# A change to a kernel

A Trainium2 kernel in Tile for eight cores. Each change is traced through the code before it is run; then its result is given, and at the end why.

## The reference

~~~python
import numpy as np
import jax
import jax.numpy as jnp
def _softmax(x, axis=-1):
    return jax.nn.softmax(x, axis=axis)
def _gelu(x):
    return jax.nn.gelu(x, approximate=True)
def _silu(x):
    return jax.nn.silu(x)
def _sigmoid(x):
    return jax.nn.sigmoid(x)
def _layernorm(x, axis=-1, eps=1e-05):
    m = jnp.mean(x, axis=axis, keepdims=True)
    v = jnp.var(x, axis=axis, keepdims=True)
    return (x - m) / jnp.sqrt(v + eps)
def _scatter_add(tgt, idx, src, axis=0):
    return tgt.at[idx].add(src)
def _segment_sum(src, seg, n):
    return jax.ops.segment_sum(src, seg, n)
kernel_name = 'mk_adj_resnorm_d1_adj_r2_9131c3'
def setup_float32(seed: int=0):
    np.random.seed(seed)
    _w = jnp.asarray
    def _rec_inputs():
        import jax
        import jax.numpy as jnp
        _gk = jax.random.key(0)
        x = -0.0005963 + 1.001 * jax.random.normal(jax.random.fold_in(_gk, 1), (2048, 256), jnp.float32)
        _a = jax.random.bernoulli(jax.random.fold_in(_gk, 2), 0.00390625, (2048, 2048))
        _af = _a.astype(jnp.float32)
        adj = _af
        return (x, adj)
    x, adj = _rec_inputs()
    def _L0_gnn_setup():
        import jax, jax.numpy as jnp
        import numpy as np
        N = 3072
        D_IN = 256
        D_OUT = 256
        DENSITY = 0.005
        key = jax.random.key(0)
        ks = jax.random.split(key, 12)
        x = jax.random.normal(ks[0], (N, D_IN), dtype=jnp.float32)
        adj_a = (jax.random.uniform(ks[1], (N, N)) < DENSITY).astype(jnp.float32)
        adj_b = (jax.random.uniform(ks[2], (N, N)) < DENSITY).astype(jnp.float32)
        W_sa = jax.random.normal(ks[3], (D_IN, D_OUT), dtype=jnp.float32) * (1.414 / np.sqrt(D_IN + D_OUT))
        a_sa = jax.random.normal(ks[4], (1, 2 * D_OUT), dtype=jnp.float32) * (1.414 / np.sqrt(1 + 2 * D_OUT))
        stdv = 1.0 / np.sqrt(D_OUT)
        W_gcnb = jax.random.uniform(ks[5], (D_IN, D_OUT), minval=-stdv, maxval=stdv, dtype=jnp.float32)
        b_gcnb = jax.random.uniform(ks[6], (D_OUT,), minval=-stdv, maxval=stdv, dtype=jnp.float32)
        s = 1.0 / np.sqrt(2 * D_IN)
        Wa = jax.random.uniform(ks[7], (1, 2 * D_IN), minval=-s, maxval=s, dtype=jnp.float32)
        ba = jax.random.uniform(ks[8], (1,), minval=-s, maxval=s, dtype=jnp.float32)
        Wb = jax.random.uniform(ks[9], (1, 2 * D_IN), minval=-s, maxval=s, dtype=jnp.float32)
        bb = jax.random.uniform(ks[10], (1,), minval=-s, maxval=s, dtype=jnp.float32)
        return {'x': x, 'adj_a': adj_a, 'adj_b': adj_b, 'W_sa': W_sa, 'a_sa': a_sa, 'W_gcnb': W_gcnb, 'b_gcnb': b_gcnb, 'Wa': Wa, 'ba': ba, 'Wb': Wb, 'bb': bb}
    _L0_gnn_all = _L0_gnn_setup()
    _L0_gnn_in = {k: v for k, v in _L0_gnn_all.items() if k in ('W_sa', 'a_sa', 'W_gcnb', 'b_gcnb', 'Wa', 'ba', 'Wb', 'bb')}
    del _L0_gnn_all
    return {'x': x, 'adj': adj, 'L0_gnn_W_sa': _L0_gnn_in['W_sa'], 'L0_gnn_a_sa': _L0_gnn_in['a_sa'], 'L0_gnn_W_gcnb': _L0_gnn_in['W_gcnb'], 'L0_gnn_b_gcnb': _L0_gnn_in['b_gcnb'], 'L0_gnn_Wa': _L0_gnn_in['Wa'], 'L0_gnn_ba': _L0_gnn_in['ba'], 'L0_gnn_Wb': _L0_gnn_in['Wb'], 'L0_gnn_bb': _L0_gnn_in['bb']}
def reference_float32(x, adj, L0_gnn_W_sa, L0_gnn_a_sa, L0_gnn_W_gcnb, L0_gnn_b_gcnb, L0_gnn_Wa, L0_gnn_ba, L0_gnn_Wb, L0_gnn_bb):
    import jax
    import jax.numpy as jnp
    def _L0_gnn_ref(x, adj_a, adj_b, W_sa, a_sa, W_gcnb, b_gcnb, Wa, ba, Wb, bb):
        import jax, jax.numpy as jnp
        import numpy as np
        N = 3072
        D_IN = 256
        D_OUT = 256
        DENSITY = 0.005
        type_sum_a = adj_a @ x
        type_sum_b = adj_b @ x
        attn_a = jax.nn.sigmoid(jnp.concatenate([type_sum_a, x], axis=1) @ Wa.T + ba)
        attn_b = jax.nn.sigmoid(jnp.concatenate([type_sum_b, x], axis=1) @ Wb.T + bb)
        h = x @ W_sa
        Hd = h.shape[1]
        s_left = h @ a_sa[0, :Hd]
        s_right = h @ a_sa[0, Hd:]
        scores = s_left[:, None] + s_right[None, :]
        e = jnp.where(adj_a != 0, jnp.exp(-jax.nn.leaky_relu(scores, 0.01)), 0.0)
        attn = e / (jnp.sum(e, axis=1, keepdims=True) + 1e-05)
        x_a = attn @ h
        x_b = adj_b @ (x @ W_gcnb) + b_gcnb
        return jax.nn.sigmoid(attn_a * x_a + attn_b * x_b)
    x = _layernorm(x + _L0_gnn_ref(x, adj, adj, L0_gnn_W_sa, L0_gnn_a_sa, L0_gnn_W_gcnb, L0_gnn_b_gcnb, L0_gnn_Wa, L0_gnn_ba, L0_gnn_Wb, L0_gnn_bb), axis=-1)
    return x
_drawn_inputs = setup_float32
def setup_float32(seed=0):
    import zlib
    import numpy as np
    out = dict(_drawn_inputs(seed))
    spreads = {}
    factors = {'L0_gnn_a_sa': 2.762, 'L0_gnn_b_gcnb': 8.0, 'L0_gnn_Wa': 2.769}
    for name, (base, spread) in spreads.items():
        noise = np.random.default_rng([zlib.crc32(name.encode()), seed]).standard_normal(out[name].shape)
        drawn = base * np.exp(spread * noise) if base else spread * noise
        out[name] = jnp.asarray(drawn.astype(out[name].dtype))
    for name, factor in factors.items():
        out[name] = (out[name] * factor).astype(out[name].dtype)
    return out
def setup_inputs():
    return {k: jnp.asarray(v).astype(jnp.bfloat16) for k, v in setup_float32(0).items()}
def reference(**inputs):
    out = reference_float32(**{k: v.astype(jnp.float32) for k, v in inputs.items()})
    return jax.tree.map(lambda v: v.astype(jnp.bfloat16), out)
~~~

## The kernel

This version passes the check below.

~~~python
import concourse.bass as bass
import concourse.tile as tile
from concourse import mybir
from concourse.libnrt import PhysicalAddress, get_dma_mask_from_physical, logical_to_physical_core_id
from concourse.masks import make_identity
F32 = mybir.dt.float32
BF = mybir.dt.bfloat16
ALU = mybir.AluOpType
ACTF = mybir.ActivationFunctionType
ENG = mybir.EngineType
GROUPS = [list(range(8))]
GS = 258
HS = 258
def input_shard_spec():
    return {
        "adj": (("core_a", "core_b", "hbm"), None),
        "x": (("core_a", "core_b", "hbm"), None),
    }
def kernel(tc, ins, outs):
    nc = tc.nc
    x, adj = ins["x"], ins["adj"]
    W, a = ins["L0_gnn_W_sa"], ins["L0_gnn_a_sa"]
    Wg, bg = ins["L0_gnn_W_gcnb"], ins["L0_gnn_b_gcnb"]
    Wa, ba, Wb, bb = ins["L0_gnn_Wa"], ins["L0_gnn_ba"], ins["L0_gnn_Wb"], ins["L0_gnn_bb"]
    out = outs[0]
    with (
        tc.sbuf_pool(name="const", bufs=1) as cp,
        tc.sbuf_pool(name="work", bufs=2) as wp,
        tc.psum_pool(name="ps_tr", bufs=2) as ptr,
        tc.psum_pool(name="ps_acc", bufs=1) as pacc,
        tc.manual_schedule(engines={ENG.PE, ENG.SP, ENG.Activation, ENG.DVE, ENG.Pool}),
    ):
        xo = cp.tile([128, 2, 256], BF, name="xo")
        W_sb = cp.tile([128, 2, 256], BF, name="W_sb")
        Wg_sb = cp.tile([128, 2, 256], BF, name="Wg_sb")
        adj_sb = [[cp.tile([128, 1024], BF, name=f"adj{t}{g}") for g in range(2)] for t in range(2)]
        awrow = cp.tile([128, 128], BF, name="awrow")
        wbrow = cp.tile([128, 128], BF, name="wbrow")
        brow = cp.tile([128, 258], BF, name="brow")
        adj_v = adj.rearrange("(p t) (g j) -> t g p j", t=2, g=2)
        nc.vector.memset(awrow[:], 0.0)
        wu = cp.tile([128, 128], BF, name="wu")
        nc.vector.memset(wu[:], 0.0)
        nc.vector.memset(wbrow[:], 0.0)
        nc.vector.memset(brow[:], 0.0)
        nc.gpsimd.dma_start(out=awrow[0:4, :], in_=a.rearrange("o (h f) -> (o h) f", h=4))
        nc.gpsimd.dma_start(out=awrow[4:8, :], in_=Wa.rearrange("o (h f) -> (o h) f", h=4))
        nc.sync.dma_start(out=xo[:], in_=x.rearrange("(p t) d -> p t d", t=2))
        nc.sync.dma_start(out=W_sb[:], in_=W.rearrange("(k p) o -> p k o", p=128))
        nc.sync.dma_start(out=Wg_sb[:], in_=Wg.rearrange("(k p) o -> p k o", p=128))
        for t in range(2):
            for g in range(2):
                nc.sync.dma_start(out=adj_sb[t][g][:], in_=adj_v[t, g])
                if (t, g) == (0, 0):
                    nc.sync.dma_start(out=wbrow[0:4, :], in_=Wb.rearrange("o (h f) -> (o h) f", h=4))
        nc.sync.dma_start(out=brow[0:1, 0:256], in_=bg.rearrange("(o f) -> o f", o=1))
        nc.sync.dma_start(out=brow[0:1, 256:257], in_=ba.rearrange("(o f) -> o f", o=1))
        nc.sync.dma_start(out=brow[0:1, 257:258], in_=bb.rearrange("(o f) -> o f", o=1))
        mhalf = cp.tile([128, 1], F32, name="mhalf")
        nc.vector.memset(mhalf[:], -0.5)
        st = [cp.tile([128, 15], F32, name=f"st{t}") for t in range(2)]
        for t in range(2):
            nc.vector.memset(st[t][:, 12:14], 0.0)
            nc.vector.memset(st[t][:, 14:15], 256e-5)
        ones = cp.tile([128, 128], BF, name="ones")
        nc.vector.memset(ones[:], 1.0)
        ident = cp.tile([128, 128], BF, name="ident")
        make_identity(nc, ident[:])
        warm = cp.tile([128, 1], F32, name="warm")
        nc.scalar.activation(out=warm[:], in_=mhalf[:], func=ACTF.Exp)
        my_g = [cp.tile([128, GS], BF, name=f"my_g{t}") for t in range(2)]
        my_h = [cp.tile([128, HS], BF, name=f"my_h{t}") for t in range(2)]
        my_s = cp.tile([128, 2], F32, name="my_s")
        all_s = cp.tile([128, 8, 2], F32, name="all_s")
        all_g = [cp.tile([128, 8, GS], BF, name=f"all_g{t}") for t in range(2)]
        all_h = [cp.tile([128, 8, HS], BF, name=f"all_h{t}") for t in range(2)]
        y_all = [cp.tile([128, 8, 256], BF, name=f"y_all{t}") for t in range(2)]
        for t in range(2):
            nc.vector.memset(my_h[t][:, 256:HS], 0.0)
        wu_ps = pacc.tile([128, 128], F32, name="U0")
        def busy(n):
            for _ in range(n):
                nc.tensor.matmul(wu_ps[:], lhsT=wu[:], rhs=wu[:], start=True, stop=True)
        busy(19)
        with tc.collective(
            replica_groups=GROUPS,
            shared_outs=[t[:] for t in (all_s, *all_g, *all_h, *y_all)],
            sems=12,
        ) as cc:
            def spread(sem, every, mine, pattern="R p d -> S p R d"):
                inc = cc.remote_dma_broadcast_einops(every, mine, remote_sem=cc.sems[sem], repeat=pattern)
                cc.wait_inc(cc.sems[sem], inc, acquire=[every])
            def to_rank0(arm, early, finish, late):
                rank = arm.logical % 8
                chip = arm.logical - rank
                def phys(lg):
                    return logical_to_physical_core_id(lg, arm.node_id_4, trn_type="TRN2")
                root = phys(chip)
                def piece(t, rs, ps, sem):
                    if rank == 0:
                        senders = [r for r in range(rs.start, rs.stop) if r]
                        inc = sum(get_dma_mask_from_physical(phys(chip + r), root).bit_count() for r in senders)
                        if senders:
                            cc.wait_inc(cc.sems[sem], inc, acquire=[y_all[t][ps, senders[0] : rs.stop, :]])
                        (nc.sync if senders or t == 0 else nc.gpsimd).dma_start(
                            out=out.rearrange("(r p t) d -> t p r d", r=8, t=2)[t][ps, rs], in_=y_all[t][ps, rs, :])
                    elif rs.start <= rank < rs.stop:
                        pa = PhysicalAddress.from_phys(root, node_id=arm.node_id_4)
                        cc.remote_dma(
                            y_all[t][ps, rank, :], y_all[t][ps, 0, :], remote_sem=cc.sems[sem], pid=pa.pnc,
                            routing_id=pa.rid, dma_engine_mask=get_dma_mask_from_physical(arm.pa.phys, root))
                for p in early:
                    piece(*p)
                finish()
                for p in late:
                    piece(*p)
            xoT = [cp.tile([128, 2, 128], BF, name=f"xoT{k}") for k in range(2)]
            for k in range(2):
                ps = ptr.tile([128, 2, 128], BF, name="aT_ps")
                for t in range(2):
                    nc.tensor.transpose(ps[:, t, :], xo[:, t, k * 128 : (k + 1) * 128], ident[:])
                (nc.scalar.copy if k == 0 else nc.vector.tensor_copy)(out=xoT[k][:], in_=ps[:])
            WT = [pacc.tile([128, 2, 128], BF, name=n) for n in ("misc", "G1")]
            for h in range(2):
                for k in range(2):
                    nc.tensor.transpose(WT[h][:, k], W_sb[:, k, h * 128 : (h + 1) * 128], ident[:])
            awT = pacc.tile([128, 128], BF, name="tps")
            nc.tensor.transpose(awT[:], awrow[:], ident[:])
            WT_sb = [cp.tile([128, 2, 128], BF, name=f"WT_sb{h}") for h in range(2)]
            nc.vector.tensor_copy(out=WT_sb[0][:], in_=WT[0][:])
            nc.scalar.copy(out=WT_sb[1][:], in_=WT[1][:])
            aT_sb = cp.tile([128, 2, 2], BF, name="aT_sb")
            nc.vector.tensor_copy(out=aT_sb[:].rearrange("p l h -> p (l h)"), in_=awT[:, 0:4])
            cols = cp.tile([128, 2, 6], BF, name="cols")
            nc.vector.tensor_copy(out=cols[:, :, 2:6:2], in_=awT[:, 4:8].rearrange("p (h k) -> p k h", h=2))
            G = [pacc.tile([128, 260], F32, name=f"G{t}") for t in range(2)]
            U = [pacc.tile([128, 260], F32, name=f"U{t}") for t in range(2)]
            def own(ps, t, cols, first=True, ks=(0, 1)):
                for k in ks:
                    nc.tensor.matmul(ps, lhsT=xoT[k][:, t, :], rhs=cols[:, k, :],
                                     start=(first and k == 0), stop=(k == 1), skip_group_check=True)
            own(G[0][:, 0:256], 0, Wg_sb)
            nc.scalar.copy(out=my_g[0][:, 0:256], in_=G[0][:, 0:256])
            own(U[0][:, 0:256], 0, W_sb, ks=(0,))
            w_ps = pacc.tile([128, 2, 2], F32, name="misc")
            for k in range(2):
                for h in range(2):
                    nc.tensor.matmul(w_ps[:, k], lhsT=WT_sb[h][:, k], rhs=aT_sb[:, :, h],
                                     start=(k == 0 and h == 0), stop=(h == 1), skip_group_check=True)
            nc.vector.tensor_copy(out=cols[:, :, 0:2], in_=w_ps[:])
            wbT = pacc.tile([128, 128], BF, name="tps")
            nc.tensor.transpose(wbT[:], wbrow[:], ident[:])
            nc.vector.tensor_copy(out=cols[:, :, 3:6:2], in_=wbT[:, 0:4].rearrange("p (h k) -> p k h", h=2))
            wlB = cp.tile([128, 2, 128], BF, name="wlB")
            nc.vector.tensor_copy(out=wlB[:], in_=w_ps[:, :, 0:1].to_broadcast([128, 2, 128]))
            own(U[0][:, 0:256], 0, W_sb, ks=(1,))
            own(U[1][:, 0:256], 1, W_sb, ks=(0,))
            s_ps = ptr.tile([128, 2, 6], F32, name="aT_ps")
            for t in range(2):
                own(s_ps[:, t], t, cols, first=(t == 0))
            nc.vector.tensor_scalar(out=my_s[:], in0=s_ps[:, :, 1], scalar1=-0.99, scalar2=None, op0=ALU.mult)
            spread(7, all_s[:], my_s[:])
            for t in range(2):
                nc.vector.tensor_copy(out=my_g[t][:, 256:258], in_=s_ps[:, t, 2:4])
            sl = cp.tile([128, 2], F32, name="sl")
            nc.vector.tensor_copy(out=sl[:], in_=s_ps[:, :, 0])
            gb = cp.tile([128, 2, 2], F32, name="gb")
            nc.vector.tensor_scalar(out=gb[:, :, 0], in0=s_ps[:, :, 4], scalar1=-1.0, scalar2=None, op0=ALU.mult)
            nc.vector.tensor_scalar(out=gb[:, :, 1], in0=s_ps[:, :, 5], scalar1=0.5, scalar2=None, op0=ALU.mult)
            own(U[1][:, 0:256], 1, W_sb, ks=(1,))
            own(G[1][:, 0:256], 1, Wg_sb)
            q = cp.tile([128, 2, 1], F32, name="q")
            nc.scalar.activation(out=q[:, :, 0], in_=my_s[:], func=ACTF.Exp, scale=0.01 / 0.99)
            el = cp.tile([128, 2], F32, name="el")
            nc.scalar.activation(out=el[:], in_=sl[:], func=ACTF.Exp, scale=0.01)
            spread(0, all_g[0][:], my_g[0][:])
            nc.vector.tensor_scalar(out=my_h[0][:, 0:256], in0=U[0][:, 0:256], scalar1=q[:, 0], scalar2=None, op0=ALU.mult)
            nc.vector.tensor_copy(out=my_h[0][:, 256:257], in_=q[:, 0])
            nc.vector.tensor_copy(out=my_h[1][:, 256:257], in_=q[:, 1])
            nc.scalar.copy(out=my_g[1][:, 0:256], in_=G[1][:, 0:256])
            spread(1, all_g[1][:], my_g[1][:])
            nc.scalar.activation(out=my_h[1][:, 0:256], in_=U[1][:, 0:256], func=ACTF.Copy, scale=q[:, 1])
            for t in range(2):
                spread(2 + t, all_h[t][:], my_h[t][:])
            aT = [[cp.tile([128, 2, 4, 128], BF, name=f"aT{t}{g}") for g in range(2)] for t in range(2)]
            eT = [[cp.tile([128, 2, 4, 128], BF, name=f"eT{t}{g}") for g in range(2)] for t in range(2)]
            E1 = [cp.tile([128, 2, 4, 2, 128], BF, name=f"E{g}") for g in range(2)]
            def transposes(t, g):
                ps = (ptr if t == 0 else pacc).tile([128, 2, 4, 128], BF, name="aT_ps" if t == 0 else f"U{g}")
                for b in range(2):
                    for r in range(4):
                        nc.tensor.transpose(
                            ps[:, b, r, :],
                            adj_sb[t][g][:, r * 256 : (r + 1) * 256].rearrange("p (q b) -> p b q", b=2)[:, b, :],
                            ident[:])
                nc.vector.tensor_copy(out=aT[t][g][:], in_=ps[:])
            transposes(0, 0)
            slB = pacc.tile([128, 260], F32, name="misc")
            for k in range(2):
                nc.tensor.matmul(slB[:, 0:256], lhsT=wlB[:, k], rhs=xoT[k][:].rearrange("p t i -> p (t i)"),
                                 start=(k == 0), stop=(k == 1), skip_group_check=True)
            transposes(0, 1)
            Gs = [pacc.tile([128, 260], F32, name=f"G{t}") for t in range(2)]
            transposes(1, 0)
            transposes(1, 1)
            for t in range(2):
                nc.tensor.matmul(Gs[t][:, 0:258], lhsT=ones[:], rhs=brow[:], start=True, stop=False, skip_group_check=True)
            eps = cp.tile([128, 2], F32, name="eps")
            nc.vector.tensor_scalar(out=eps[:], in0=el[:], scalar1=1e-5, scalar2=None, op0=ALU.mult)
            def bound(g, b):
                for r4 in range(4):
                    nc.scalar.activation(out=E1[g][:, b, r4].rearrange("p t i -> p (t i)"), in_=slB[:, 0:256], func=ACTF.Exp,
                                         scale=-0.99, bias=all_s[:, g * 4 + r4, b : b + 1])
            mk = [[cp.tile([128, 2, 4, 128], BF, name=f"mk{t}{g}") for g in range(2)] for t in range(2)]
            def mask(t, g):
                nc.vector.tensor_scalar(out=mk[t][g][:], in0=aT[t][g][:], scalar1=0.0, scalar2=None, op0=ALU.not_equal)
            def weights(t, g, b=slice(0, 2)):
                nc.vector.tensor_tensor(
                    out=eT[t][g][:, b].rearrange("p b r i -> p (b r) i"), in0=mk[t][g][:, b].rearrange("p b r i -> p (b r) i"),
                    in1=E1[g][:, b, :, t, :].rearrange("p b r i -> p (b r) i"), op=ALU.min)
            Us = [(pacc.tile([128, 129], F32, name=f"U{t}"), ptr.tile([128, 128], F32, name="aT_ps")) for t in range(2)]
            def agg(t, b, g):
                for r4 in range(4):
                    nc.tensor.matmul(Gs[t][:, 0:258], lhsT=aT[t][g][:, b, r4, :], rhs=all_g[b][:, g * 4 + r4, 0:258],
                                     start=False, stop=(b == 1 and g == 1 and r4 == 3), skip_group_check=True)
            def attend(t, b, part, gs=(0, 1)):
                ps, sl = Us[t][part], (slice(128, 257), slice(0, 128))[part]
                for g in gs:
                    for r4 in range(4):
                        nc.tensor.matmul(ps[:], lhsT=eT[t][g][:, b, r4, :], rhs=all_h[b][:, g * 4 + r4, sl],
                                         start=(g == 0 and b == 0 and r4 == 0), stop=(g == 1 and b == 1 and r4 == 3))
            attb = [cp.tile([128, 1], F32, name=f"attb{t}") for t in range(2)]
            iatt = [cp.tile([128, 1], F32, name=f"iatt{t}") for t in range(2)]
            zg = [cp.tile([128, 256], F32, name=f"zg{t}") for t in range(2)]
            def gate(t):
                nc.scalar.activation(out=attb[t][:], in_=Gs[t][:, 257:258], func=ACTF.Tanh, scale=0.5, bias=gb[:, t, 1:2])
                nc.scalar.activation(out=iatt[t][:], in_=Gs[t][:, 256:257], func=ACTF.Exp, scale=-1.0, bias=gb[:, t, 0:1])
            def att_b(t):
                nc.vector.tensor_scalar(out=attb[t][:], in0=attb[t][:], scalar1=0.5, scalar2=0.5, op0=ALU.mult, op1=ALU.add)
                nc.scalar.activation(out=zg[t][:], in_=Gs[t][:, 0:256], func=ACTF.Copy, scale=attb[t][:])
            def att_a(t):
                nc.vector.tensor_scalar(out=iatt[t][:], in0=iatt[t][:], scalar1=1.0, scalar2=1e30, op0=ALU.add, op1=ALU.min)
            hs = [slice(128, 256), slice(0, 128)]
            z = [cp.tile([128, 256], F32, name=f"z{t}") for t in range(2)]
            th = [cp.tile([128, 256], F32, name=f"th{t}") for t in range(2)]
            y = [cp.tile([128, 256], F32, name=f"y{t}") for t in range(2)]
            den = [cp.tile([128, 2], F32, name=f"den{t}") for t in range(2)]
            ea = [cp.tile([128, 1], F32, name=f"ea{t}") for t in range(2)]
            mv = [cp.tile([128, 2], F32, name=f"mv{t}") for t in range(2)]
            rstd = [cp.tile([128, 1], F32, name=f"rstd{t}") for t in range(2)]
            def steps(t):
                def norm():
                    nc.vector.tensor_scalar(out=den[t][:, 0:1], in0=Us[t][0][:, 128:129], scalar1=eps[:, t : t + 1],
                                            scalar2=iatt[t][:], op0=ALU.add, op1=ALU.mult)
                def norm_act():
                    nc.scalar.activation(out=den[t][:, 0:1], in_=Us[t][0][:, 128:129], func=ACTF.Identity, scale=iatt[t][:], bias=ea[t][:])
                def ea_():
                    nc.vector.tensor_tensor(out=ea[t][:], in0=eps[:, t : t + 1], in1=iatt[t][:], op=ALU.mult)
                def inv():
                    nc.vector.reciprocal(out=den[t][:, 1:2], in_=den[t][:, 0:1])
                def comb(h):
                    s = hs[h]
                    nc.vector.scalar_tensor_tensor(out=z[t][:, s], in0=Us[t][h][:, 0:128], scalar=den[t][:, 1:2],
                                                   in1=zg[t][:, s], op0=ALU.mult, op1=ALU.add)
                    nc.scalar.activation(out=th[t][:, s], in_=z[t][:, s], func=ACTF.Tanh, scale=0.5)
                def resid(s):
                    nc.vector.scalar_tensor_tensor(out=y[t][:, s], in0=th[t][:, s], scalar=0.5, in1=xo[:, t, s],
                                                   op0=ALU.mult, op1=ALU.add)
                def stats(h):
                    nc.vector.bn_stats(out=st[t][:, h * 6 : h * 6 + 6], in_=y[t][:, hs[h]])
                def aggr():
                    nc.vector.bn_aggr(out=mv[t][:], in_=st[t][:])
                def power():
                    nc.gpsimd.tensor_tensor(out=rstd[t][:], in0=mv[t][:, 1:2], in1=mhalf[:], op=ALU.pow)
                def centre():
                    nc.vector.tensor_scalar(out=y[t][:], in0=y[t][:], scalar1=mv[t][:, 0:1], scalar2=None, op0=ALU.subtract)
                def emit_act():
                    nc.scalar.activation(out=y_all[t][:, 0, :], in_=y[t][:], func=ACTF.Copy, scale=rstd[t][:])
                def emit():
                    nc.vector.tensor_scalar(out=y_all[t][:, 0, :], in0=y[t][:], scalar1=rstd[t][:], scalar2=None, op0=ALU.mult)
                return {"attb": lambda: att_b(t), "atta": lambda: att_a(t), "norm": norm, "normact": norm_act, "ea": ea_, "inv": inv, "z0": lambda: comb(0), "z1": lambda: comb(1),
                        "y0": lambda: resid(hs[0]), "y1": lambda: resid(hs[1]),
                        "s0": lambda: stats(0), "s1": lambda: stats(1), "aggr": aggr, "power": power, "centre": centre, "emit": emit, "emitact": emit_act}
            f = [steps(t) for t in range(2)]
            def run(text):
                for step in text.split():
                    f[int(step[0])][step[1:]]()
            for g in range(2):
                for t in range(2):
                    mask(t, g)
            for b in range(2):
                for g in range(2):
                    bound(g, b)
            def half(t, b):
                for g in range(2):
                    agg(t, b, g)
            first, second = slice(0, 1), slice(1, 2)
            for b in range(2):
                for t in range(2):
                    half(t, b)
            for t in range(2):
                for g in range(2):
                    weights(t, g, first)
            gate(0)
            weights(0, 0, second)
            weights(1, 0, second)
            weights(0, 1, second)
            run("0attb 0atta")
            gate(1)
            weights(1, 1, second)
            for b in range(2):
                for part in range(2):
                    attend(0, b, part)
            run("0norm 1attb 1atta 0inv 0z0 0z1 1ea 0y0 0y1 0s0")
            for part in range(2):
                for b in range(2):
                    attend(1, b, part)
            run("1normact 1inv 0s1 1z0 0aggr 0power 1z1 0centre 0emitact 1y0 1y1 1s0 1s1 1aggr 1centre")
            for arm in tc.SwitchCoreId([ENG.Pool, ENG.SP, ENG.DVE]):
                whole = slice(0, 128)
                to_rank0(
                    arm,
                    [(0, slice(0, 1), whole, None), (0, slice(1, 2), whole, 4), (0, slice(2, 4), whole, 11), (0, slice(4, 8), slice(0, 48), 5),
                     (0, slice(4, 8), slice(48, 128), 6)],
                    lambda: run("1power 1emit"),
                    [(1, slice(0, 1), whole, None), (1, slice(1, 4), whole, 8), (1, slice(4, 8), slice(0, 80), 9), (1, slice(4, 8), slice(80, 128), 10)])
~~~

## The check

Each version is built for the chip and then run in the instruction-level simulator with its race detector on. The run must end, and the outputs must be finite and agree with the reference within bounds. A version can fail by a data race, a semaphore race, a deadlock, NaN or inf, wrong values, a read of memory that it has not written, or a refusal by the build. The simulator fills memory that was never written with NaN and refuses most reads of bytes that still belong to an earlier tile. Tile gives a tile its slot at its first write; tiles of one tag take their slots in the order in which the code first writes them, while other ready work may be reordered; a deadlock over slots is found when the kernel is built.

## Change 1, to the kernel above

~~~diff
--- before.py
+++ after.py
@@ -204,7 +204,7 @@
             transposes(1, 0)
             transposes(1, 1)
             for t in range(2):
-                nc.tensor.matmul(Gs[t][:, 0:258], lhsT=ones[:], rhs=brow[:], start=True, stop=False, skip_group_check=True)
+                nc.tensor.matmul(Gs[t][:, 256:258], lhsT=ones[:], rhs=brow[:, 256:258], start=True, stop=False, skip_group_check=True)
             eps = cp.tile([128, 2], F32, name="eps")
             nc.vector.tensor_scalar(out=eps[:], in0=el[:], scalar1=1e-5, scalar2=None, op0=ALU.mult)
             def bound(g, b):
~~~

### Trace

1. The diff has one hunk. Inside `for t in range(2):` the bias matmul's output shrinks from `Gs[t][:, 0:258]` to `Gs[t][:, 256:258]`, and its moving operand from `brow[:]` to `brow[:, 256:258]`. It touches PSUM tags `G0` and `G1`, and the buffers `ones` and `brow`. Flags, count and place on TensorE are unchanged, and no semaphore or pool line changes.

2. Legality. `lhsT=ones[:]` is [128, 128] BF and the new rhs is [128, 2] BF, giving [128, 2] F32. The output begins at byte 256*4 = 1024 of the tile and ends at 1032. The tile is 260*4 = 1040 bytes, inside one 2 KiB bank. The rhs starts at byte 512 of a `brow` row, a multiple of 2. Shapes and alignment are legal.

3. Who writes the new operand? `nc.vector.memset(brow[:], 0.0)` fills all rows, then DMAs put `ba` into `brow[0:1, 256:257]` and `bb` into `brow[0:1, 257:258]`. Both are tracked on the tile, so the matmul waits for them. With `ones` as weights, every output row receives the column sum, which is `ba` in column 256 and `bb` in column 257. Those bytes are defined and correct.

4. Is the slot handover still ordered? The earlier `G[t]` tiles are read by `nc.scalar.copy(out=my_g[0]...)` and `nc.scalar.copy(out=my_g[1]...)`. `Gs[t]` takes the slot at its first write, still this matmul, so that write still waits on the old tile's release. Later `agg` matmuls follow on TensorE, where the Trainium skill's tensor-engine page says matmuls start and complete in program order. A narrower first write therefore opens no race against the ScalarE copies.

5. Do columns 0:256 now get a read of stale data? `agg` runs with `start=False` over `Gs[t][:, 0:258]`. The Trainium skill's PSUM page says `first_mm` clears the written bits of the whole 2 KiB bank across the quadrants written, whichever bytes it writes. M is 128, so all four quadrants are covered. After the bias matmul, columns 0:256 have clear bits and 256:258 have set bits.

6. Run `agg` by hand for t = 0. First trip b=0, g=0, r4=0: columns 0:256 overwrite and set their bits, while 256:258 add onto `ba`, `bb`. A middle trip, b=0, g=1, r4=0, adds everywhere. The last, b=1, g=1, r4=3, adds with stop=True. That is 16 contractions of 128, or 2048 neighbours. No old `G` value survives, so the suspicion of stale or NaN data closes through the bank-wide clear. t = 1 behaves alike in its own bank.

7. What do columns 0:256 hold at the end? Only `adj @ (x @ W_gcnb)`. The reference has `x_b = adj_b @ (x @ W_gcnb) + b_gcnb`. Is `bg` added elsewhere? It lands in `brow[0:1, 0:256]`, whose only reader was the old matmul. `my_g[t][:, 0:256]` is a copy of `G[t]`, formed from `xoT` and `Wg_sb` alone. `att_b` makes `zg = Gs[:, 0:256] * attb`, and `comb` adds the attention part; neither adds a bias. The term is lost from all 2048 rows.

8. How large is the loss? `b_gcnb` is uniform in ±1/16 and then scaled by 8, so ±0.5, with rms about 0.29. It is multiplied by `attn_b`, rms about 0.55, then passes through a sigmoid with slope near 0.2. The error before normalisation is about 0.03 rms, with peaks near 0.1. `x` has unit spread, so layernorm barely rescales it, and per-column random signs are not removed by subtracting the row mean. About 3 percent of output rms, systematic, stands well above bf16 rounding of about 0.2 percent. The exact bound is not printed.

9. Remaining places: columns 256 and 257 still feed `gate` with correct values. The denominator stays positive, so no NaN arises. The collectives and `to_rank0` carry the same shapes and counts.

10. Weighing: races, stale reads and the build all close, the stale read by the bank-wide bit clear. The certain fault is the missing `b_gcnb`, giving finite but shifted outputs on every schedule. The forecast is wrong values; the remaining doubt is only whether the tolerance admits about 3 percent.

Verdict before the run: it gives wrong values (chance of passing: 10 in 100).

### Result

The version gave wrong values.

~~~text
AssertionError: relative error 3.232633e-02 > 2e-2
assert 0.03232633134017516 < 0.02
~~~

## Why change 1 failed

Another version passed the same check. Against the failing version (the hunks that bear on the fault; 3 others are left out):

~~~diff
--- before.py
+++ after.py
@@ -204,7 +204,7 @@
             transposes(1, 0)
             transposes(1, 1)
             for t in range(2):
-                nc.tensor.matmul(Gs[t][:, 256:258], lhsT=ones[:], rhs=brow[:, 256:258], start=True, stop=False, skip_group_check=True)
+                nc.tensor.matmul(Gs[t][:, 0:258], lhsT=ones[:], rhs=brow[:], start=True, stop=False, skip_group_check=True)
             eps = cp.tile([128, 2], F32, name="eps")
             nc.vector.tensor_scalar(out=eps[:], in0=el[:], scalar1=1e-5, scalar2=None, op0=ALU.mult)
             def bound(g, b):
~~~

The message is a comparison failure: relative error 3.232633e-02 against a bound of 2e-2. The cause is the narrowed bias matmul, `nc.tensor.matmul(Gs[t][:, 256:258], lhsT=ones[:], rhs=brow[:, 256:258], ...)`. The old form put `brow[0:1, 0:256]`, which holds `b_gcnb`, into columns 0:256 of `Gs[t]` for every row. No other printed line reads those 256 columns of `brow`, so the reference's `+ b_gcnb` disappears.

The result stays finite. By the Trainium skill's PSUM page, a `first_mm` matmul clears the written bits of the whole 2 KiB bank in the quadrants it writes, so the first `agg` matmul overwrites columns 0:256 and later ones add. Those columns therefore end as `adj @ (x @ W_gcnb)` without the bias. `att_b` scales them into `zg`, `comb` adds the attention part, and the tanh and layernorm follow. The bias is uniform in ±1/16 times 8, so ±0.5, and each column's shift is the same signed value in all rows up to the gate.

Rule: the reference code requires the term; the message supplies the bound. The printed hunk of the repair restores `Gs[t][:, 0:258]` with `rhs=brow[:]` and cures the fault; the kernel before the change, which differs from the failing version in this line alone, passes too. A chip would compute the same wrong values, since the instructions themselves omit the term.

The trace in hindsight. The forecast was right. Step 7 decided it: `bg` lands in `brow[0:1, 0:256]`, whose only reader was the replaced matmul. Step 8 estimated about 3 percent; the message gives 3.23, though the estimate's gate and slope figures were rough guesses, and the bound it called unprinted is 2e-2. The result settles the one doubt left open, whether the tolerance would admit the loss. Recounts hold: output bytes 1024 to 1032 in a 1040-byte tile, 16 matmuls of 128 rows for 2048 neighbours, bias rms about 0.29.

The "16 contractions" of step 6 need both values of b, which the loops supply.

To carry over. When a matmul that seeds an accumulation is narrowed, list which operand columns lose their only reader and which reference term they carried; a bank-wide clear can keep the remaining sum finite and hide the loss.
